# A change to a kernel

A Trainium2 kernel in Tile for eight cores. Each change is traced through the code before it is run; then its result is given, and at the end why.

## The inputs

From the reference program:

~~~python
kernel_name = 'mk_conv_preact_d2_conv_nhwc256_r2_291665'
_drawn_inputs = setup_float32
def setup_float32(seed: int=0):
    np.random.seed(seed)
    _w = jnp.asarray
    def _rec_inputs():
        import jax
        import jax.numpy as jnp
        _gk = jax.random.key(0)
        x = 7.22e-05 + 1 * jax.random.normal(jax.random.fold_in(_gk, 1), (32, 32, 32, 128), jnp.float32)
        return x
    x = _rec_inputs()
    def _L0_conv_setup():
        import jax, jax.numpy as jnp
        import numpy as np
        B, V, H, CIN, S = (32, 32, 32, 128, 128)
        key = jax.random.key(0)
        k1, k2 = jax.random.split(key)
        x = jax.random.normal(k1, (B, V, H, CIN), dtype=jnp.float32)
        accumulators = jax.random.uniform(k2, (V, H, CIN, S), dtype=jnp.float32, minval=0.1, maxval=1.1)
        return {'x': x, 'accumulators': accumulators}
    _L0_conv_all = _L0_conv_setup()
    _L0_conv_in = {k: v for k, v in _L0_conv_all.items() if k in ('accumulators',)}
    del _L0_conv_all
    def _L1_conv_setup():
        import jax, jax.numpy as jnp
        import numpy as np
        NEG_SLOPE = 0.01
        LN_EPS = 1e-05
        L2_EPS = 1e-12
        key = jax.random.key(0)
        ks = jax.random.split(key, 8)
        B, T, N, C = (16, 32, 32, 128)
        local_feat = jax.random.normal(ks[0], (B, T, N, C), dtype=jnp.float32)
        global_feat = jax.random.normal(ks[1], (B, C), dtype=jnp.float32)
        pos = jax.random.normal(ks[2], (B, T * N, 3), dtype=jnp.float32)
        adj_w = jax.random.normal(ks[3], (C, C), dtype=jnp.float32) * (1.0 / np.sqrt(C))
        affine_w = jax.random.normal(ks[4], (C, C), dtype=jnp.float32) * np.sqrt(2.0 / C)
        affine_b = jnp.zeros((C,), dtype=jnp.float32)
        ln_g = jnp.ones((C,), dtype=jnp.float32)
        ln_b = jnp.zeros((C,), dtype=jnp.float32)
        return {'local_feat': local_feat, 'global_feat': global_feat, 'pos': pos, 'adj_w': adj_w, 'affine_w': affine_w, 'affine_b': affine_b, 'ln_g': ln_g, 'ln_b': ln_b}
    _L1_conv_all = _L1_conv_setup()
    _L1_conv_in = {k: v for k, v in _L1_conv_all.items() if k in ('global_feat', 'pos', 'adj_w', 'affine_w', 'affine_b', 'ln_g', 'ln_b')}
    del _L1_conv_all
    return {'x': x, 'L0_conv_accumulators': _L0_conv_in['accumulators'], 'L1_conv_global_feat': _L1_conv_in['global_feat'], 'L1_conv_pos': _L1_conv_in['pos'], 'L1_conv_adj_w': _L1_conv_in['adj_w'], 'L1_conv_affine_w': _L1_conv_in['affine_w'], 'L1_conv_affine_b': _L1_conv_in['affine_b'], 'L1_conv_ln_g': _L1_conv_in['ln_g'], 'L1_conv_ln_b': _L1_conv_in['ln_b']}
def setup_float32(seed=0):
    import zlib
    import numpy as np
    out = dict(_drawn_inputs(seed))
    spreads = {'L1_conv_affine_b': (0.0, 0.1), 'L1_conv_ln_g': (1.0, 0.2), 'L1_conv_ln_b': (0.0, 0.1)}
    factors = {}
    for name, (base, spread) in spreads.items():
        noise = np.random.default_rng([zlib.crc32(name.encode()), seed]).standard_normal(out[name].shape)
        drawn = base * np.exp(spread * noise) if base else spread * noise
        out[name] = jnp.asarray(drawn.astype(out[name].dtype))
    for name, factor in factors.items():
        out[name] = (out[name] * factor).astype(out[name].dtype)
    return out
def setup_inputs():
    return {k: jnp.asarray(v).astype(jnp.bfloat16) for k, v in setup_float32(0).items()}
~~~

## The kernel

This version passes the check below.

~~~python
import numpy as np
from concourse import mybir
import concourse.bass as bass
from concourse.libnrt import PhysicalAddress
from concourse.replica_groups import get_dma_mask_from_physical, logical_to_physical_core_id
BF = mybir.dt.bfloat16
F = mybir.dt.float32
ALU = mybir.AluOpType
ACT = mybir.ActivationFunctionType
AX = mybir.AxisListType
ENG = mybir.EngineType
G8 = [list(range(8))]
LN2 = 0.6931471805599453
def input_shard_spec():
    a = ("core_a", "core_b", "hbm")
    return {
        "x": (None, a, None, None),
        "L0_conv_accumulators": (a, None, None, None),
    }
def kernel(tc, ins, outs):
    nc = tc.nc
    x_d = ins["x"][:, :, :, :]
    acc_d = ins["L0_conv_accumulators"][:, :, :, :]
    out_d = outs[0][:, :, :, :].rearrange("b h w c -> (b h w) c")
    pid = nc.sync.partition_id()
    nc.scalar.preload_act_table_set("natural_log_exp_and_others")
    from contextlib import ExitStack
    es = ExitStack()
    with es:
        const = es.enter_context(tc.sbuf_pool(name="const", bufs=1))
        main = es.enter_context(tc.sbuf_pool(name="main", bufs=1))
        work = es.enter_context(tc.sbuf_pool(name="work", bufs=2))
        epool = es.enter_context(tc.sbuf_pool(name="epool", bufs=4))
        xt = main.tile([128, 32, 128], BF, name="xt")
        xv = x_d.rearrange("b v h c -> (b v) h c")
        for k in range(4):
            nc.sync.dma_start(out=xt[:, 8 * k:8 * k + 8, :], in_=xv[:, 8 * k:8 * k + 8, :])
        accv = acc_d.rearrange("v (q two) (k j) s -> (two k) v q (j s)", two=2, j=2)
        acc = [main.tile([128, 4, 4, 256], BF, name="acc%d" % i) for i in range(4)]
        W = const.tile([128, 128], BF, name="W")
        Aw = const.tile([128, 128], BF, name="Aw")
        vecs = const.tile([128, 3, 128], BF, name="vecs")
        nc.scalar.dma_start(out=W[:], in_=ins["L1_conv_adj_w"][:, :])
        nc.scalar.dma_start(out=Aw[:], in_=ins["L1_conv_affine_w"][:, :])
        for i, n in enumerate(("L1_conv_affine_b", "L1_conv_ln_g", "L1_conv_ln_b")):
            nc.scalar.dma_start(out=vecs[:, i, :], in_=ins[n][:].partition_broadcast(128))
        for i in range(4):
            for v in range(4):
                nc.sync.dma_start(out=acc[i][:, v], in_=accv[:, v, 4 * i:4 * i + 4])
        ident = const.tile([128, 128], BF, name="ident")
        nc.gpsimd.memset(ident[:], 0.0)
        nc.gpsimd.affine_select(out=ident[:], in_=ident[:], compare_op=ALU.not_equal, fill=1.0, base=0,
                                pattern=[[-1, 128]], channel_multiplier=1)
        def block_ones(t, cols, step_p, step_c, width, val):
            nc.gpsimd.memset(t, val)
            nc.gpsimd.affine_select(out=t, in_=t, compare_op=ALU.is_ge, fill=0.0, base=0,
                                    pattern=[[-step_c, cols]], channel_multiplier=step_p)
            nc.gpsimd.affine_select(out=t, in_=t, compare_op=ALU.is_ge, fill=0.0, base=width - 1,
                                    pattern=[[step_c, cols]], channel_multiplier=-step_p)
        bsel = const.tile([128, 32], BF, name="bsel")
        block_ones(bsel[:], 32, 1, 4, 4, 2.0 ** -12)
        bselT = const.tile([32, 128], F, name="bselT")
        nc.gpsimd.memset(bselT[:], 1.0)
        nc.gpsimd.affine_select(out=bselT[:], in_=bselT[:], compare_op=ALU.is_ge, fill=0.0, base=0,
                                pattern=[[1, 128]], channel_multiplier=-4)
        nc.gpsimd.affine_select(out=bselT[:], in_=bselT[:], compare_op=ALU.is_ge, fill=0.0, base=3,
                                pattern=[[-1, 128]], channel_multiplier=4)
        gavg = const.tile([128, 32, 4], F, name="gavg")
        nc.gpsimd.memset(gavg[:], 0.25)
        nc.gpsimd.affine_select(out=gavg[:], in_=gavg[:], compare_op=ALU.is_ge, fill=0.0, base=0,
                                pattern=[[-4, 32], [0, 4]], channel_multiplier=1)
        nc.gpsimd.affine_select(out=gavg[:], in_=gavg[:], compare_op=ALU.is_ge, fill=0.0, base=3,
                                pattern=[[4, 32], [0, 4]], channel_multiplier=-1)
        ones = const.tile([128, 1], BF, name="ones")
        nc.gpsimd.memset(ones[:], 1.0)
        rnb = const.tile([128, 1], F, name="rnb")
        nc.gpsimd.memset(rnb[:], 20 * LN2)
        sb_ = const.tile([128, 1], F, name="sb_")
        nc.gpsimd.memset(sb_[:], -12 * LN2)
        esel = const.tile([128, 32, 64], BF, name="esel")
        nc.gpsimd.tensor_copy(esel[:], ident[:, 0:32].rearrange("p (h o) -> p h o", o=1).broadcast_to([128, 32, 64]))
        e_t = [main.tile([128, 4, 4, 33], BF, name="e%d" % i) for i in range(3)]
        for t in e_t:
            nc.gpsimd.memset(t[:, :, :, 32:33], 1.0)
        rhs2 = const.tile([128, 256], BF, name="rhs2")
        bcB = const.tile([128, 2, 128], BF, name="bcB")
        hs = [main.tile([128, 8, 129], BF, name="hs%d" % i) for i in range(2)]
        for t in hs:
            nc.gpsimd.memset(t[:, :, 128:129], 1.0)
        ps0 = tc.psum_pool(name="ps0", bufs=1)
        with ps0 as ps:
            awt = ps.tile([128, 128], BF, name="awt")
            nc.tensor.transpose(awt[:], Aw[:], ident[:])
            am = const.tile([128, 1], F, name="am")
            nc.vector.tensor_reduce(am[:], awt[:], axis=AX.X, op=ALU.add)
            nc.vector.tensor_scalar(am[:], am[:], 1.0 / 128, None, op0=ALU.mult)
            nc.vector.tensor_scalar(rhs2[:, 0:128], awt[:], am[:], None, op0=ALU.subtract)
            nc.vector.tensor_copy(rhs2[:, 128:256], W[:])
            bm = const.tile([128, 1], F, name="bm")
            nc.vector.tensor_reduce(bm[:], vecs[:, 0, :], axis=AX.X, op=ALU.add)
            nc.vector.tensor_scalar(bm[:], bm[:], 1.0 / 128, None, op0=ALU.mult)
            for i in range(2):
                nc.vector.tensor_scalar(bcB[:, i, :], vecs[:, 0, :], bm[:], None, op0=ALU.subtract)
            x2 = main.tile([128, 32, 128], BF, name="x2")
            s1 = ps.tile([32, 2, 128], F, name="s1")
            s2 = ps.tile([32, 2, 128], F, name="s2")
            xm = main.tile([128, 32, 32], BF, name="xm")
            xm1 = main.tile([128, 32, 32, 2], BF, name="xm1")
            for k in range(4):
                xk = xt[:, 8 * k:8 * k + 8, :]
                x2k = x2[:, 8 * k:8 * k + 8, :]
                nc.vector.tensor_tensor(x2k, xk, xk, op=ALU.mult)
                for h in range(8):
                    f = dict(start=(k == 0 and h == 0), stop=(k == 3 and h == 7), skip_group_check=True)
                    nc.tensor.matmul(s1[:, 0], lhsT=bsel[:], rhs=xt[:, 8 * k + h], **f)
                for h in range(8):
                    f = dict(start=(k == 0 and h == 0), stop=(k == 3 and h == 7), skip_group_check=True)
                    nc.tensor.matmul(s2[:, 0], lhsT=bsel[:], rhs=x2[:, 8 * k + h], **f)
            st = const.tile([32, 64], F, name="st")
            nc.vector.tensor_reduce(st[:, 0:32], s1[:, 0].rearrange("b (g i) -> b g i", i=4), axis=AX.X, op=ALU.add)
            nc.vector.tensor_reduce(st[:, 32:64], s2[:, 0].rearrange("b (g i) -> b g i", i=4), axis=AX.X, op=ALU.add)
            sg = const.tile([32, 8, 64], F, name="sg")
            with tc.collective(replica_groups=G8, shared_outs=[sg[:]], sems=1) as cc:
                inc = cc.remote_dma_broadcast_einops(sg[:], st[:], remote_sem=cc.sems[0], repeat="R p f -> S p R f")
                cc.wait_inc(cc.sems[0], inc, acquire=[sg[:]])
            for k in range(2):
                xk = xt[:, 16 * k:16 * k + 16, :].rearrange("p h (g i) -> p (h g) i", i=4)
                xmk = xm1[:, 16 * k:16 * k + 16].rearrange("p h g i -> p (h g) i")
                nc.vector.tensor_tensor(xmk, xk[:, :, 0:2], xk[:, :, 2:4], op=ALU.max)
                nc.vector.tensor_tensor(xm[:, 16 * k:16 * k + 16].rearrange("p h g -> p (h g)"), xmk[:, :, 0], xmk[:, :, 1], op=ALU.max)
            mv = const.tile([32, 64], F, name="mv")
            nc.vector.tensor_reduce(mv[:], sg.rearrange("b r f -> b f r"), axis=AX.X, op=ALU.add)
            ss = const.tile([32, 64], F, name="ss")
            tmp = const.tile([32, 32], F, name="tmp")
            nc.vector.tensor_tensor(tmp[:], mv[:, 0:32], mv[:, 0:32], op=ALU.mult)
            nc.vector.tensor_tensor(tmp[:], mv[:, 32:64], tmp[:], op=ALU.subtract)
            nc.vector.tensor_scalar(tmp[:], tmp[:], 0.0, 1e-5, op0=ALU.max, op1=ALU.add)
            nc.scalar.activation(tmp[:], tmp[:], ACT.Ln)
            nc.scalar.activation(ss[:, 0:32], tmp[:], ACT.Exp, scale=-0.5)
            nc.vector.scalar_tensor_tensor(ss[:, 32:64], mv[:, 0:32], -1.0, ss[:, 0:32], op0=ALU.mult, op1=ALU.mult)
            sse = ps.tile([128, 64], F, name="sse")
            nc.tensor.matmul(sse[:], lhsT=bselT[:], rhs=ss[:], start=True, stop=True)
            ssc = const.tile([128, 2, 32], BF, name="ssc")
            nc.vector.tensor_copy(ssc[:], sse.rearrange("p (t g) -> p t g", t=2))
            ssx = const.tile([128, 2, 128], BF, name="ssx")
            nc.vector.tensor_copy(ssx.rearrange("p t (g i) -> p (t g) i", i=4),
                                  ssc.rearrange("p t (g i) -> p (t g) i", i=1).broadcast_to([128, 64, 4]))
            nc.vector.tensor_tensor(xm[:], xm[:], ssc[:, 0:1, :].broadcast_to([128, 32, 32]), op=ALU.mult)
            nc.vector.tensor_tensor(xm[:], xm[:], ssc[:, 1:2, :].broadcast_to([128, 32, 32]), op=ALU.add)
            mx = const.tile([128, 128], BF, name="mx")
            nc.gpsimd.memset(mx[:, 32:128], 0.0)
            nc.vector.tensor_reduce(mx[:, 0:32], xm[:], axis=AX.X, op=ALU.max)
            mtp = ps.tile([128, 128], BF, name="mtp")
            nc.tensor.transpose(mtp[:], mx[:], ident[:])
            mT = const.tile([128, 128], BF, name="mT")
            mTn = const.tile([128, 2, 128], BF, name="mTn")
            nc.vector.tensor_copy(mT[:], mtp[:])
            for j in range(2):
                nc.vector.tensor_scalar(mTn[:, j, :], mtp[:], -1.0, None, op0=ALU.mult)
        xs = x2
        Y = main.tile([128, 4, 8, 128], BF, name="Y")
        x1 = [main.tile([128, 8, 128], BF, name="x1_%d" % i) for i in range(4)]
        bst = main.tile([128, 4, 4, 6], F, name="bst")
        def bn(b, ch):
            nc.vector.bn_stats(bst[:, b, ch, :], Y[:, ch].rearrange("p r (b f) -> p r b f", b=4)[:, :, b, :])
        with tc.collective(replica_groups=G8, shared_outs=[Y[:]], sems=4) as cc, \
                tc.psum_pool(name="psL0", bufs=2, reuse_waits="tile") as ps:
            def l0_exp(u):
                ch, u2 = divmod(u, 2)
                if u2 == 0:
                    sl = slice(8 * ch, 8 * ch + 8)
                    nc.vector.tensor_tensor(xs[:, sl, :], xt[:, sl, :], ssx[:, 0:1, :].broadcast_to([128, 8, 128]), op=ALU.mult)
                    nc.vector.tensor_tensor(xs[:, sl, :], xs[:, sl, :], ssx[:, 1:2, :].broadcast_to([128, 8, 128]), op=ALU.add)
                et = e_t[u % 3]
                yp = ps.tile([128, 2, 2, 128], F, name="yp")
                for q in range(2):
                    h0 = 4 * u + 2 * q
                    nc.tensor.matmul(yp[:, q], lhsT=esel[:, h0:h0 + 2, :].rearrange("p h k -> p (h k)"), rhs=mTn[:],
                                     start=(q == 0), stop=False, skip_group_check=True)
                    for j in range(2):
                        nc.tensor.matmul(yp[:, q, j], lhsT=xs[:, h0:h0 + 2, :].rearrange("p h (k j) -> p j (h k)", j=2)[:, j],
                                         rhs=ident[:], start=False, stop=True, skip_group_check=True)
                nc.scalar.activation(et.rearrange("p a v b -> p a b v")[:, :, 0:32, :],
                                     yp.rearrange("p q j (b v) -> p (q j) b v", v=4), ACT.Exp)
            def l0_out(u):
                ch, u2 = divmod(u, 2)
                et = e_t[u % 3]
                pt = ps.tile([128, 2, 512], F, name="pt")
                for q in range(2):
                    for v in range(4):
                        sl0 = (4 * q + v) * 33
                        for j in range(2):
                            for ab in range(2):
                                nc.tensor.matmul(pt[:, ab, sl0:sl0 + 33],
                                                 lhsT=acc[ch][64 * ab:64 * ab + 64, v, 2 * u2 + q, 128 * j:128 * j + 128],
                                                 rhs=et[64 * ab:64 * ab + 64, 2 * q + j, v, :],
                                                 start=(j == 0), stop=(j == 1), skip_group_check=True)
                R = ps.tile([128, 4, 128], F, name="R")
                for hh in range(4):
                    h = 4 * u + hh
                    nc.tensor.matmul(R[:, hh], lhsT=xt[:, h, :], rhs=ident[:], start=(hh == 0), stop=False, skip_group_check=True)
                    nc.tensor.matmul(R[:, hh], lhsT=esel[:, h, 0:1].broadcast_to([128, 128]), rhs=mT[:], start=False, stop=True, skip_group_check=True)
                L = work.tile([128, 4, 4, 33], F, name="L")
                nc.scalar.activation(L.rearrange("p (q a) v b -> p a q (v b)", a=2), pt[:, :, 0:264].rearrange("p a (q f) -> p a q f", q=2), ACT.Ln)
                T = work.tile([128, 4, 4, 32], F, name="T")
                nc.gpsimd.tensor_tensor(T.rearrange("p h v b -> p (h v) b"), L.rearrange("p h v b -> p (h v) b")[:, :, 0:32],
                                        L.rearrange("p h v b -> p (h v) b")[:, :, 32:33].broadcast_to([128, 16, 32]), op=ALU.subtract)
                xo = x1[ch].rearrange("p s (b v j) -> p j v (s b)", b=4, v=4)[:, 4 * u2:4 * u2 + 4]
                nc.vector.tensor_tensor(xo, T[:], R.rearrange("p h (b v) -> p h v b", v=4), op=ALU.add)
                if u2 == 1:
                    inc = cc.remote_dma_broadcast_einops(Y[:, ch], x1[ch][:], remote_sem=cc.sems[ch], rearrange="R P S F -> S P R F")
                    incs.append(inc)
            incs = []
            with tc.manual_schedule(engines={ENG.PE}):
                l0_exp(0)
                for u in range(8):
                    if u < 7:
                        l0_exp(u + 1)
                    l0_out(u)
            for ch in range(4):
                cc.wait_inc(cc.sems[ch], incs[ch], acquire=[Y[:, ch]])
            for b in range(4):
                for ch in range(4):
                    bn(b, ch)
        gat = [main.tile([128, 8, 512], BF, name="gat%d" % i) for i in range(8)]
        obs = [main.tile([128, 4, 128], BF, name="ob%d" % i) for i in range(8)]
        gm = const.tile([128, 4, 4], F, name="gm")
        m2 = const.tile([128, 4, 2], F, name="m2")
        bag = const.tile([128, 4, 2], F, name="bag")
        nmr = const.tile([128, 4], F, name="nmr")
        with tc.collective(replica_groups=G8, shared_outs=[t[:] for t in gat], sems=8) as cc, \
                tc.psum_pool(name="psS", bufs=3, reuse_waits="tile") as psS, \
                tc.psum_pool(name="psU", bufs=2, reuse_waits="tile") as psU, \
                tc.psum_pool(name="psM", bufs=1, reuse_waits="tile") as psM:
            def gn_finish(b0, b1):
                n = b1 - b0
                for b in range(b0, b1):
                    nc.vector.bn_aggr(bag[:, b], bst[:, b])
                nc.vector.tensor_copy(m2[:, b0:b1, 0], bag[:, b0:b1, 0])
                nc.vector.tensor_tensor(m2[:, b0:b1, 1], bag[:, b0:b1, 0], bag[:, b0:b1, 0], op=ALU.mult)
                nc.vector.tensor_tensor(m2[:, b0:b1, 1], m2[:, b0:b1, 1], bag[:, b0:b1, 1], op=ALU.add)
                gp = psM.tile([128, n, 2], F, name="gp", tag="misc")
                nc.tensor.matmul(gp.rearrange("p b t -> p (b t)"), lhsT=gavg.rearrange("p a b -> p (a b)"),
                                 rhs=m2[:, b0:b1, :].rearrange("p b t -> p (b t)"), start=True, stop=True)
                a = slice(b0, b1)
                nc.vector.tensor_copy(gm[:, a, 0:2], gp[:])
                nc.vector.tensor_tensor(gm[:, a, 2], gm[:, a, 0], gm[:, a, 0], op=ALU.mult)
                nc.vector.tensor_tensor(gm[:, a, 2], gm[:, a, 1], gm[:, a, 2], op=ALU.subtract)
                nc.vector.tensor_scalar(gm[:, a, 2], gm[:, a, 2], 0.0, 1e-5, op0=ALU.max, op1=ALU.add)
                nc.scalar.activation(gm[:, a, 3], gm[:, a, 2], ACT.Ln)
                nc.scalar.activation(gm[:, a, 3], gm[:, a, 3], ACT.Exp, scale=-0.5)
                nc.vector.scalar_tensor_tensor(nmr[:, a], gm[:, a, 0], -1.0, gm[:, a, 3], op0=ALU.mult, op1=ALU.mult)
            st_ = [dict() for _ in range(4)]
            def pro_g(b):
                g = work.tile([128, 4, 8, 32], BF, name="g")
                nc.vector.tensor_scalar(g[:], Y.rearrange("p a r (b f) -> p a r b f", b=4)[:, :, :, b, :],
                                        gm[:, b, 3:4], nmr[:, b:b + 1], op0=ALU.mult, op1=ALU.add)
                gf = g.rearrange("p a r f -> p (a r f)")
                g2 = work.tile([128, 1024], BF, name="g2")
                (nc.vector if b == 0 else nc.gpsimd).tensor_tensor(g2[:], gf, gf, op=ALU.mult)
                q = work.tile([128, 8, 128], BF, name="q")
                st_[b].update(gf=gf, g2=g2, q=q)
            def pro_x(b):
                xc = work.tile([128, 8, 128], BF, name="xc")
                for ch in range(4):
                    nc.gpsimd.tensor_copy(xc.rearrange("p j (r v ch) -> p ch r v j", ch=4, v=4)[:, ch],
                                          Y[:, ch].rearrange("p r (b v j) -> p r b v j", b=4, v=4)[:, :, b])
                st_[b].update(xc=xc)
            def pro_n(b):
                nq = psM.tile([128, 8], F, name="nq", tag="misc")
                g2 = st_[b]["g2"]
                for i in range(8):
                    nc.tensor.matmul(nq[:, i:i + 1], lhsT=g2[:, 128 * i:128 * i + 128], rhs=ones[:], start=True, stop=True, skip_group_check=True)
                rn = work.tile([128, 2, 8], F, name="rn")
                nc.vector.tensor_scalar(rn[:, 0], nq[:], 1e-24, None, op0=ALU.max)
                nc.scalar.activation(rn[:, 0], rn[:, 0], ACT.Ln, scale=2.0 ** 40)
                nc.scalar.activation(rn[:, 0], rn[:, 0], ACT.Exp, scale=-0.5, bias=rnb[:])
                nc.vector.tensor_scalar(rn[:, 1], rn[:, 0], 5.0, None, op0=ALU.mult)
                st_[b].update(rn=rn)
            def pro_hq(b, i2):
                hst, gf, q, rn = hs[b % 2], st_[b]["gf"], st_[b]["q"], st_[b]["rn"]
                hq = psM.tile([128, 2, 256], F, name="hq", tag="misc")
                for k in range(2):
                    i = 2 * i2 + k
                    nc.tensor.matmul(hq[:, k], lhsT=gf[:, 128 * i:128 * i + 128], rhs=rhs2[:], start=True, stop=True, skip_group_check=True)
                nc.vector.tensor_tensor(q[:, 2 * i2:2 * i2 + 2, :], hq[:, :, 128:256],
                                        rn[:, 0, 2 * i2:2 * i2 + 2].rearrange("p (i o) -> p i o", o=1).broadcast_to([128, 2, 128]), op=ALU.mult)
                nc.vector.tensor_tensor(hst[:, 2 * i2:2 * i2 + 2, 0:128], hq[:, :, 0:128], bcB[:], op=ALU.add)
            def pro_q(b):
                q = st_[b]["q"]
                qT = psM.tile([128, 8, 128], BF, name="qT", tag="misc")
                for i in range(8):
                    nc.tensor.transpose(qT[:, i], q[:, i], ident[:])
                qn = work.tile([128, 8, 128], BF, name="qn")
                nc.vector.tensor_copy(qn.rearrange("d j (rv ch) -> d ch rv j", ch=4),
                                      qT.rearrange("d (ch a) (r4 f) -> d ch (a r4 f)", ch=4, r4=4).rearrange("d ch (rv j) -> d ch rv j", j=8))
                st_[b].update(qf=qn.rearrange("d j p -> d (j p)"))
            us, Es = {}, {}
            def core_s(k):
                un, i = divmod(k, 8)
                b, hf = divmod(un, 2)
                S = psS.tile([128, 512], F, name="S")
                nc.tensor.matmul(S[:], lhsT=st_[b]["gf"][:, 128 * i:128 * i + 128], rhs=st_[b]["qf"][:, 512 * hf:512 * hf + 512], start=True, stop=True)
                E = epool.tile([128, 512], BF, name="E")
                nc.scalar.activation(E[:], S[:], ACT.Exp, scale=st_[b]["rn"][:, 1, i:i + 1])
                Es[k] = E
            def core_av(k):
                un, i = divmod(k, 8)
                if i == 0:
                    us[un] = psU.tile([128, 2, 512], F, name="u")
                u, E = us[un], Es.pop(k)
                for jj in range(4):
                    c0 = (jj % 2) * 129
                    nc.tensor.matmul(u[:, jj // 2, c0:c0 + 129], lhsT=E[:, 128 * jj:128 * jj + 128], rhs=hs[(un // 2) % 2][:, i, :],
                                     start=(i == 0 and jj % 2 == 0), stop=(i == 7), skip_group_check=True)
            ts_ = {}
            def post_a(un):
                u = us.pop(un)
                u4 = u[:, :, 0:258].rearrange("p a (c f) -> p a c f", c=2)
                sm = work.tile([128, 3, 4], F, name="sm")
                nc.scalar.activation(sm[:, 0].rearrange("p (a c) -> p a c", a=2), u4[:, :, :, 128], ACT.Square, scale=1e-5 ** 0.5)
                ust = work.tile([128, 4, 6], F, name="ust")
                uag = work.tile([128, 4, 2], F, name="uag")
                for jj in range(4):
                    nc.vector.bn_stats(ust[:, jj], u4[:, jj // 2, jj % 2, 0:128])
                for jj in range(4):
                    nc.vector.bn_aggr(uag[:, jj], ust[:, jj])
                nc.vector.tensor_tensor(sm[:, 1], uag[:, :, 1], sm[:, 0], op=ALU.add)
                nc.scalar.activation(sm[:, 2], sm[:, 1], ACT.Ln, scale=2.0 ** -24)
                nc.scalar.activation(sm[:, 2], sm[:, 2], ACT.Exp, scale=-0.5, bias=sb_[:])
                t = work.tile([128, 4, 128], BF, name="t")
                nc.vector.tensor_tensor(t.rearrange("p (a c) f -> p a c f", a=2), u4[:, :, :, 0:128],
                                        sm[:, 2].rearrange("p (a c o) -> p a c o", a=2, o=1).broadcast_to([128, 2, 2, 128]), op=ALU.mult)
                nc.gpsimd.tensor_tensor(t[:], t[:], vecs[:, 1:2, :].broadcast_to([128, 4, 128]), op=ALU.mult)
                nc.gpsimd.tensor_tensor(t[:], t[:], vecs[:, 2:3, :].broadcast_to([128, 4, 128]), op=ALU.add)
                t2 = work.tile([128, 4, 128], BF, name="t2")
                nc.vector.scalar_tensor_tensor(t2[:], t[:], 0.01, t[:], op0=ALU.mult, op1=ALU.max)
                ts_[un] = t2
            def post_b(un):
                b, hf = divmod(un, 2)
                t2 = ts_.pop(un)
                ym = psM.tile([128, 4, 128], BF, name="ym", tag="misc")
                for jj in range(4):
                    nc.tensor.transpose(ym[:, jj], st_[b]["xc"][:, 4 * hf + jj], ident[:])
                nc.vector.tensor_tensor(obs[un][:], t2[:], ym[:], op=ALU.add)
            def send(un):
                b, hf = divmod(un, 2)
                obf = obs[un].rearrange("p j c -> p (j c)")
                for arm in tc.SwitchCoreId([ENG.Pool], n=128):
                    r = arm.logical % 8
                    root = arm.logical - r
                    d = logical_to_physical_core_id(root, 0)
                    if r == 0:
                        if un == 0:
                            cc.wait_entry_barrier(synchronizes=[t_[:] for t_ in gat])
                        n_inc = sum(bin(get_dma_mask_from_physical(logical_to_physical_core_id(root + k, 0), d)).count("1") for k in range(1, 8))
                        cc.wait_inc(cc.sems[un], n_inc, acquire=[gat[un][:]])
                    else:
                        dst = PhysicalAddress.from_phys(d)
                        cc.remote_dma(gat[un][:, r, :], obf, remote_sem=cc.sems[un], pid=dst.pnc, routing_id=dst.rid,
                                      dma_engine_mask=get_dma_mask_from_physical(arm.pa.phys, d))
                ov = out_d.rearrange("(r b p f) c -> p r b (f c)", r=8, b=4, f=8)[:, :, b, 512 * hf:512 * hf + 512]
                nc.sync.dma_start(out=ov[:, 0], in_=obf, cond=(pid == 0))
                nc.sync.dma_start(out=ov[:, 1:8], in_=gat[un][:, 1:8], cond=(pid == 0))
            inj = {}
            def at(k, f, *a):
                inj.setdefault(k, []).append((f, a))
            for b in range(1, 4):
                o = 16 * (b - 1)
                at(o + 2, pro_g, b)
                at(o + 3, pro_x, b)
                at(o + 5, pro_n, b)
                for i2 in range(4):
                    at(o + 7 + i2, pro_hq, b, i2)
                at(o + 11, pro_q, b)
            for un in range(8):
                o = 8 * (un + 1)
                at(o, post_a, un)
                at(o + 4, post_b, un)
                at(o + 6, send, un)
            with tc.manual_schedule(engines={ENG.PE}):
                gn_finish(0, 1)
                pro_g(0)
                pro_n(0)
                for i2 in range(4):
                    pro_hq(0, i2)
                pro_q(0)
                pro_x(0)
                core_s(0)
                core_s(1)
                gn_finish(1, 4)
                for k in range(64):
                    if k + 2 < 64:
                        core_s(k + 2)
                    for f, a in inj.pop(k, ()):
                        f(*a)
                    core_av(k)
                for k in sorted(inj):
                    for f, a in inj[k]:
                        f(*a)
~~~

## The check

Each version is built for the chip and then run in the instruction-level simulator with its race detector on. The run must end, and the outputs must be finite and agree with the reference within bounds. A version can fail by a data race, a semaphore race, a deadlock, NaN or inf, wrong values, a read of memory that it has not written, or a refusal by the build. The simulator fills memory that was never written with NaN and refuses most reads of bytes that still belong to an earlier tile. Tile gives a tile its slot at its first write; tiles of one tag take their slots in the order in which the code first writes them, while other ready work may be reordered; a deadlock over slots is found when the kernel is built.

## Change 1, to the kernel above

~~~diff
--- before.py
+++ after.py
@@ -40,17 +40,14 @@
         W = const.tile([128, 128], BF, name="W")
         Aw = const.tile([128, 128], BF, name="Aw")
         vecs = const.tile([128, 3, 128], BF, name="vecs")
-        nc.scalar.dma_start(out=W[:], in_=ins["L1_conv_adj_w"][:, :])
-        nc.scalar.dma_start(out=Aw[:], in_=ins["L1_conv_affine_w"][:, :])
+        nc.sync.dma_start(out=W[:], in_=ins["L1_conv_adj_w"][:, :])
+        nc.sync.dma_start(out=Aw[:], in_=ins["L1_conv_affine_w"][:, :])
         for i, n in enumerate(("L1_conv_affine_b", "L1_conv_ln_g", "L1_conv_ln_b")):
-            nc.scalar.dma_start(out=vecs[:, i, :], in_=ins[n][:].partition_broadcast(128))
+            nc.sync.dma_start(out=vecs[:, i, :], in_=ins[n][:].partition_broadcast(128))
+        acc_loads = []
         for i in range(4):
             for v in range(4):
-                nc.sync.dma_start(out=acc[i][:, v], in_=accv[:, v, 4 * i:4 * i + 4])
-        ident = const.tile([128, 128], BF, name="ident")
-        nc.gpsimd.memset(ident[:], 0.0)
-        nc.gpsimd.affine_select(out=ident[:], in_=ident[:], compare_op=ALU.not_equal, fill=1.0, base=0,
-                                pattern=[[-1, 128]], channel_multiplier=1)
+                acc_loads.append(nc.sync.dma_start(out=acc[i][:, v], in_=accv[:, v, 4 * i:4 * i + 4]))
         def block_ones(t, cols, step_p, step_c, width, val):
             nc.gpsimd.memset(t, val)
             nc.gpsimd.affine_select(out=t, in_=t, compare_op=ALU.is_ge, fill=0.0, base=0,
@@ -59,6 +56,10 @@
                                     pattern=[[step_c, cols]], channel_multiplier=-step_p)
         bsel = const.tile([128, 32], BF, name="bsel")
         block_ones(bsel[:], 32, 1, 4, 4, 2.0 ** -12)
+        ident = const.tile([128, 128], BF, name="ident")
+        nc.gpsimd.memset(ident[:], 0.0)
+        nc.gpsimd.affine_select(out=ident[:], in_=ident[:], compare_op=ALU.not_equal, fill=1.0, base=0,
+                                pattern=[[-1, 128]], channel_multiplier=1)
         bselT = const.tile([32, 128], F, name="bselT")
         nc.gpsimd.memset(bselT[:], 1.0)
         nc.gpsimd.affine_select(out=bselT[:], in_=bselT[:], compare_op=ALU.is_ge, fill=0.0, base=0,
@@ -78,7 +79,9 @@
         sb_ = const.tile([128, 1], F, name="sb_")
         nc.gpsimd.memset(sb_[:], -12 * LN2)
         esel = const.tile([128, 32, 64], BF, name="esel")
-        nc.gpsimd.tensor_copy(esel[:], ident[:, 0:32].rearrange("p (h o) -> p h o", o=1).broadcast_to([128, 32, 64]))
+        nid = const.tile([128, 32], BF, name="nid")
+        nc.gpsimd.tensor_scalar(nid[:], ident[:, 0:32], -1.0, None, op0=ALU.mult)
+        nc.gpsimd.tensor_copy(esel[:], nid[:].rearrange("p (h o) -> p h o", o=1).broadcast_to([128, 32, 64]))
         e_t = [main.tile([128, 4, 4, 33], BF, name="e%d" % i) for i in range(3)]
         for t in e_t:
             nc.gpsimd.memset(t[:, :, :, 32:33], 1.0)
@@ -87,20 +90,27 @@
         hs = [main.tile([128, 8, 129], BF, name="hs%d" % i) for i in range(2)]
         for t in hs:
             nc.gpsimd.memset(t[:, :, 128:129], 1.0)
+        zt = const.tile([128, 512], BF, name="zt")
+        nc.vector.memset(zt[:], 0.0)
+        def warm(pool, n, **kw):
+            d = pool.tile([128, 512], F, name="warm", **kw)
+            for _ in range(n):
+                nc.tensor.matmul(d[:], lhsT=zt[:, 0:128], rhs=zt[:], start=True, stop=True, skip_group_check=True)
+        mxs = [const.tile([128, 128], BF, name="mx%d" % i) for i in range(2)]
+        mTs = [const.tile([128, 128], BF, name="mT%d" % i) for i in range(2)]
+        for t in mxs:
+            nc.gpsimd.memset(t[:], 0.0)
+        MR = [slice(0, 8), slice(8, 32)]
+        xs = main.tile([128, 32, 128], BF, name="xs")
+        def xs_scale(ch):
+            sl = slice(8 * ch, 8 * ch + 8)
+            nc.vector.tensor_tensor(xs[:, sl, :], xt[:, sl, :], ssx[:, 0:1, :].broadcast_to([128, 8, 128]), op=ALU.mult)
+        def xs_shift(ch):
+            sl = slice(8 * ch, 8 * ch + 8)
+            nc.vector.tensor_tensor(xs[:, sl, :], xs[:, sl, :], ssx[:, 1:2, :].broadcast_to([128, 8, 128]), op=ALU.add)
         ps0 = tc.psum_pool(name="ps0", bufs=1)
-        with ps0 as ps:
-            awt = ps.tile([128, 128], BF, name="awt")
-            nc.tensor.transpose(awt[:], Aw[:], ident[:])
-            am = const.tile([128, 1], F, name="am")
-            nc.vector.tensor_reduce(am[:], awt[:], axis=AX.X, op=ALU.add)
-            nc.vector.tensor_scalar(am[:], am[:], 1.0 / 128, None, op0=ALU.mult)
-            nc.vector.tensor_scalar(rhs2[:, 0:128], awt[:], am[:], None, op0=ALU.subtract)
-            nc.vector.tensor_copy(rhs2[:, 128:256], W[:])
-            bm = const.tile([128, 1], F, name="bm")
-            nc.vector.tensor_reduce(bm[:], vecs[:, 0, :], axis=AX.X, op=ALU.add)
-            nc.vector.tensor_scalar(bm[:], bm[:], 1.0 / 128, None, op0=ALU.mult)
-            for i in range(2):
-                nc.vector.tensor_scalar(bcB[:, i, :], vecs[:, 0, :], bm[:], None, op0=ALU.subtract)
+        with ps0 as ps, tc.manual_schedule(engines={ENG.PE, ENG.DVE}):
+            warm(ps, 6)
             x2 = main.tile([128, 32, 128], BF, name="x2")
             s1 = ps.tile([32, 2, 128], F, name="s1")
             s2 = ps.tile([32, 2, 128], F, name="s2")
@@ -119,6 +129,7 @@
             st = const.tile([32, 64], F, name="st")
             nc.vector.tensor_reduce(st[:, 0:32], s1[:, 0].rearrange("b (g i) -> b g i", i=4), axis=AX.X, op=ALU.add)
             nc.vector.tensor_reduce(st[:, 32:64], s2[:, 0].rearrange("b (g i) -> b g i", i=4), axis=AX.X, op=ALU.add)
+            warm(ps, 12)
             sg = const.tile([32, 8, 64], F, name="sg")
             with tc.collective(replica_groups=G8, shared_outs=[sg[:]], sems=1) as cc:
                 inc = cc.remote_dma_broadcast_einops(sg[:], st[:], remote_sem=cc.sems[0], repeat="R p f -> S p R f")
@@ -129,7 +140,9 @@
                 nc.vector.tensor_tensor(xmk, xk[:, :, 0:2], xk[:, :, 2:4], op=ALU.max)
                 nc.vector.tensor_tensor(xm[:, 16 * k:16 * k + 16].rearrange("p h g -> p (h g)"), xmk[:, :, 0], xmk[:, :, 1], op=ALU.max)
             mv = const.tile([32, 64], F, name="mv")
-            nc.vector.tensor_reduce(mv[:], sg.rearrange("b r f -> b f r"), axis=AX.X, op=ALU.add)
+            red = nc.vector.tensor_reduce(mv[:], sg.rearrange("b r f -> b f r"), axis=AX.X, op=ALU.add)
+            for d in acc_loads[4:]:
+                tc.add_manual_dep(d.ins, red.ins.name, mybir.DependencyInfo(mybir.DependencyClass.Sync, mybir.DependencyReason.DATA))
             ss = const.tile([32, 64], F, name="ss")
             tmp = const.tile([32, 32], F, name="tmp")
             nc.vector.tensor_tensor(tmp[:], mv[:, 0:32], mv[:, 0:32], op=ALU.mult)
@@ -145,19 +158,23 @@
             ssx = const.tile([128, 2, 128], BF, name="ssx")
             nc.vector.tensor_copy(ssx.rearrange("p t (g i) -> p (t g) i", i=4),
                                   ssc.rearrange("p t (g i) -> p (t g) i", i=1).broadcast_to([128, 64, 4]))
-            nc.vector.tensor_tensor(xm[:], xm[:], ssc[:, 0:1, :].broadcast_to([128, 32, 32]), op=ALU.mult)
-            nc.vector.tensor_tensor(xm[:], xm[:], ssc[:, 1:2, :].broadcast_to([128, 32, 32]), op=ALU.add)
-            mx = const.tile([128, 128], BF, name="mx")
-            nc.gpsimd.memset(mx[:, 32:128], 0.0)
-            nc.vector.tensor_reduce(mx[:, 0:32], xm[:], axis=AX.X, op=ALU.max)
-            mtp = ps.tile([128, 128], BF, name="mtp")
-            nc.tensor.transpose(mtp[:], mx[:], ident[:])
-            mT = const.tile([128, 128], BF, name="mT")
-            mTn = const.tile([128, 2, 128], BF, name="mTn")
-            nc.vector.tensor_copy(mT[:], mtp[:])
-            for j in range(2):
-                nc.vector.tensor_scalar(mTn[:, j, :], mtp[:], -1.0, None, op0=ALU.mult)
-        xs = x2
+            def m_part(i):
+                x_ = xm[:, MR[i], :]
+                n = MR[i].stop - MR[i].start
+                nc.vector.tensor_tensor(x_, x_, ssc[:, 0:1, :].broadcast_to([128, n, 32]), op=ALU.mult)
+                nc.vector.tensor_tensor(x_, x_, ssc[:, 1:2, :].broadcast_to([128, n, 32]), op=ALU.add)
+                nc.vector.tensor_reduce(mxs[i][:, MR[i]], x_, axis=AX.X, op=ALU.max)
+                mtp = ps.tile([128, 128], BF, name="mtp%d" % i)
+                nc.tensor.transpose(mtp[:], mxs[i][:], ident[:])
+                return mtp
+            mtp = m_part(0)
+            xs_scale(0)
+            nc.vector.tensor_copy(mTs[0][:], mtp[:])
+            xs_shift(0)
+            mtp = m_part(1)
+            xs_scale(1)
+            nc.vector.tensor_copy(mTs[1][:], mtp[:])
+            xs_shift(1)
         Y = main.tile([128, 4, 8, 128], BF, name="Y")
         x1 = [main.tile([128, 8, 128], BF, name="x1_%d" % i) for i in range(4)]
         bst = main.tile([128, 4, 4, 6], F, name="bst")
@@ -167,15 +184,14 @@
                 tc.psum_pool(name="psL0", bufs=2, reuse_waits="tile") as ps:
             def l0_exp(u):
                 ch, u2 = divmod(u, 2)
-                if u2 == 0:
-                    sl = slice(8 * ch, 8 * ch + 8)
-                    nc.vector.tensor_tensor(xs[:, sl, :], xt[:, sl, :], ssx[:, 0:1, :].broadcast_to([128, 8, 128]), op=ALU.mult)
-                    nc.vector.tensor_tensor(xs[:, sl, :], xs[:, sl, :], ssx[:, 1:2, :].broadcast_to([128, 8, 128]), op=ALU.add)
+                if u2 == 0 and ch > 1:
+                    xs_scale(ch)
+                    xs_shift(ch)
                 et = e_t[u % 3]
                 yp = ps.tile([128, 2, 2, 128], F, name="yp")
                 for q in range(2):
                     h0 = 4 * u + 2 * q
-                    nc.tensor.matmul(yp[:, q], lhsT=esel[:, h0:h0 + 2, :].rearrange("p h k -> p (h k)"), rhs=mTn[:],
+                    nc.tensor.matmul(yp[:, q], lhsT=esel[:, h0:h0 + 2, :].rearrange("p h k -> p (h k)"), rhs=mTs[min(ch, 1)].rearrange("p (o f) -> p o f", o=1).broadcast_to([128, 2, 128]),
                                      start=(q == 0), stop=False, skip_group_check=True)
                     for j in range(2):
                         nc.tensor.matmul(yp[:, q, j], lhsT=xs[:, h0:h0 + 2, :].rearrange("p h (k j) -> p j (h k)", j=2)[:, j],
@@ -199,7 +215,7 @@
                 for hh in range(4):
                     h = 4 * u + hh
                     nc.tensor.matmul(R[:, hh], lhsT=xt[:, h, :], rhs=ident[:], start=(hh == 0), stop=False, skip_group_check=True)
-                    nc.tensor.matmul(R[:, hh], lhsT=esel[:, h, 0:1].broadcast_to([128, 128]), rhs=mT[:], start=False, stop=True, skip_group_check=True)
+                    nc.tensor.matmul(R[:, hh], lhsT=ident[:, h:h + 1].broadcast_to([128, 128]), rhs=mTs[min(ch, 1)][:], start=False, stop=True, skip_group_check=True)
                 L = work.tile([128, 4, 4, 33], F, name="L")
                 nc.scalar.activation(L.rearrange("p (q a) v b -> p a q (v b)", a=2), pt[:, :, 0:264].rearrange("p a (q f) -> p a q f", q=2), ACT.Ln)
                 T = work.tile([128, 4, 4, 32], F, name="T")
@@ -211,17 +227,35 @@
                     inc = cc.remote_dma_broadcast_einops(Y[:, ch], x1[ch][:], remote_sem=cc.sems[ch], rearrange="R P S F -> S P R F")
                     incs.append(inc)
             incs = []
-            with tc.manual_schedule(engines={ENG.PE}):
+            def arrived(ch):
+                cc.wait_inc(cc.sems[ch], incs[ch], acquire=[Y[:, ch]])
+            with tc.manual_schedule(engines={ENG.PE, ENG.DVE}):
                 l0_exp(0)
+                awt = ps.tile([128, 2, 512], BF, name="awt", tag="pt")
+                nc.tensor.transpose(awt[:, 0, 0:128], Aw[:], ident[:])
+                am = const.tile([128, 1], F, name="am")
+                nc.vector.tensor_reduce(am[:], awt[:, 0, 0:128], axis=AX.X, op=ALU.add)
+                nc.vector.tensor_scalar(am[:], am[:], 1.0 / 128, None, op0=ALU.mult)
+                nc.vector.tensor_scalar(rhs2[:, 0:128], awt[:, 0, 0:128], am[:], None, op0=ALU.subtract)
+                nc.vector.tensor_copy(rhs2[:, 128:256], W[:])
+                bm = const.tile([128, 1], F, name="bm")
+                nc.vector.tensor_reduce(bm[:], vecs[:, 0, :], axis=AX.X, op=ALU.add)
+                nc.vector.tensor_scalar(bm[:], bm[:], 1.0 / 128, None, op0=ALU.mult)
+                for i in range(2):
+                    nc.vector.tensor_scalar(bcB[:, i, :], vecs[:, 0, :], bm[:], None, op0=ALU.subtract)
                 for u in range(8):
                     if u < 7:
                         l0_exp(u + 1)
                     l0_out(u)
-            for ch in range(4):
-                cc.wait_inc(cc.sems[ch], incs[ch], acquire=[Y[:, ch]])
-            for b in range(4):
-                for ch in range(4):
-                    bn(b, ch)
+                    if u in (4, 6):
+                        arrived(u // 2 - 2)
+                        for b in range(4):
+                            bn(b, u // 2 - 2)
+                arrived(2)
+                for b in range(4):
+                    bn(b, 2)
+                arrived(3)
+                bn(0, 3)
         gat = [main.tile([128, 8, 512], BF, name="gat%d" % i) for i in range(8)]
         obs = [main.tile([128, 4, 128], BF, name="ob%d" % i) for i in range(8)]
         gm = const.tile([128, 4, 4], F, name="gm")
@@ -261,9 +295,9 @@
                 q = work.tile([128, 8, 128], BF, name="q")
                 st_[b].update(gf=gf, g2=g2, q=q)
             def pro_x(b):
-                xc = work.tile([128, 8, 128], BF, name="xc")
+                xc = work.tile([128, 1024], BF, name="xc")
                 for ch in range(4):
-                    nc.gpsimd.tensor_copy(xc.rearrange("p j (r v ch) -> p ch r v j", ch=4, v=4)[:, ch],
+                    nc.vector.tensor_copy(xc.rearrange("p (r v ch j) -> p ch r v j", ch=4, v=4, j=8)[:, ch],
                                           Y[:, ch].rearrange("p r (b v j) -> p r b v j", b=4, v=4)[:, :, b])
                 st_[b].update(xc=xc)
             def pro_n(b):
@@ -328,20 +362,23 @@
                 nc.vector.tensor_tensor(sm[:, 1], uag[:, :, 1], sm[:, 0], op=ALU.add)
                 nc.scalar.activation(sm[:, 2], sm[:, 1], ACT.Ln, scale=2.0 ** -24)
                 nc.scalar.activation(sm[:, 2], sm[:, 2], ACT.Exp, scale=-0.5, bias=sb_[:])
+                ts_[un] = (u4, sm)
+            def post_t(un):
+                u4, sm = ts_[un]
                 t = work.tile([128, 4, 128], BF, name="t")
                 nc.vector.tensor_tensor(t.rearrange("p (a c) f -> p a c f", a=2), u4[:, :, :, 0:128],
                                         sm[:, 2].rearrange("p (a c o) -> p a c o", a=2, o=1).broadcast_to([128, 2, 2, 128]), op=ALU.mult)
                 nc.gpsimd.tensor_tensor(t[:], t[:], vecs[:, 1:2, :].broadcast_to([128, 4, 128]), op=ALU.mult)
                 nc.gpsimd.tensor_tensor(t[:], t[:], vecs[:, 2:3, :].broadcast_to([128, 4, 128]), op=ALU.add)
+                ts_[un] = t
+            def post_b(un):
+                b, hf = divmod(un, 2)
+                t = ts_.pop(un)
                 t2 = work.tile([128, 4, 128], BF, name="t2")
                 nc.vector.scalar_tensor_tensor(t2[:], t[:], 0.01, t[:], op0=ALU.mult, op1=ALU.max)
-                ts_[un] = t2
-            def post_b(un):
-                b, hf = divmod(un, 2)
-                t2 = ts_.pop(un)
                 ym = psM.tile([128, 4, 128], BF, name="ym", tag="misc")
                 for jj in range(4):
-                    nc.tensor.transpose(ym[:, jj], st_[b]["xc"][:, 4 * hf + jj], ident[:])
+                    nc.tensor.transpose(ym[:, jj], st_[b]["xc"].rearrange("p (t j) -> p j t", j=8)[:, 4 * hf + jj], ident[:])
                 nc.vector.tensor_tensor(obs[un][:], t2[:], ym[:], op=ALU.add)
             def send(un):
                 b, hf = divmod(un, 2)
@@ -367,18 +404,21 @@
                 inj.setdefault(k, []).append((f, a))
             for b in range(1, 4):
                 o = 16 * (b - 1)
-                at(o + 2, pro_g, b)
+                at(o + 1, pro_g, b)
                 at(o + 3, pro_x, b)
-                at(o + 5, pro_n, b)
-                for i2 in range(4):
-                    at(o + 7 + i2, pro_hq, b, i2)
-                at(o + 11, pro_q, b)
+                at(o + 4, pro_n, b)
+                at(o + 5, pro_hq, b, 0)
+                at(o + 6, pro_hq, b, 1)
+                at(o + 7, pro_hq, b, 2)
+                at(o + 8, pro_hq, b, 3)
+                at(o + 10, pro_q, b)
             for un in range(8):
                 o = 8 * (un + 1)
                 at(o, post_a, un)
-                at(o + 4, post_b, un)
+                at(o + 2, post_t, un)
+                at(o + 5, post_b, un)
                 at(o + 6, send, un)
-            with tc.manual_schedule(engines={ENG.PE}):
+            with tc.manual_schedule(engines={ENG.PE, ENG.DVE}):
                 gn_finish(0, 1)
                 pro_g(0)
                 pro_n(0)
@@ -388,6 +428,8 @@
                 pro_x(0)
                 core_s(0)
                 core_s(1)
+                for b in range(1, 4):
+                    bn(b, 3)
                 gn_finish(1, 4)
                 for k in range(64):
                     if k + 2 < 64:
~~~

### Trace

1. Hunks in order.
 - W, Aw and vecs loads move to the sync queue; `acc_loads` collects the 16 acc loads; ident moves below bsel.
 - `nid` is the negated ident, and esel is now a copy of nid.
 - New tiles: `zt` [128,512] BF, `mxs`, `mTs` (two each), `xs` 8192 B per partition; helpers `warm`, `xs_scale`, `xs_shift`.
 - ps0: manual order for PE and DVE, a `warm` bank, awt moved out, `mtp0`/`mtp1`.
 - Manual dependencies tie `acc_loads[4:]` to `red`.
 - `m_part` splits the maxima over heads 0:8 and 8:32.
 - psL0: mTs broadcast as rhs, awt under tag "pt", `arrived(ch)` and bn interleaved, PE and DVE manual.
 - pro_x: xc becomes flat [128,1024] and its copy goes from gpsimd to vector.
 - post_a splits into post_a, post_t, post_b; injection offsets change; the last section becomes manual on PE and DVE; bn(1..3, 3) moves there.

2. Signs. yp was `esel * mTn` = ident·(−m); it is now (−ident)·m, the same. R used `esel[:, h, 0:1]`, which would be negative now, but the new line reads `ident[:, h:h + 1]`, so +m remains. `mTs[min(ch, 1)]`: u=0,1 use heads 0..7, the columns that `mxs[0]` fills; u=2..7 use heads 8..31 from `mxs[1]`. The other columns are zeroed by `nc.gpsimd.memset(t[:], 0.0)`. Values agree.

3. PSUM. ps0 has warm, s1, s2, sse, mtp0, mtp1: 6 banks of 8. psL0: yp 1, pt 2, R 1, times 2 = 8; awt is [128,2,512] BF = 2048 B and fits inside a pt slot. awt takes the first pt slot and is read to the end (`rhs2[:, 0:128]`) before l0_out(1) needs that slot again, and both engines follow the written order. The last section is 3 + 4 + 1 = 8. No overflow.

4. SBUF, in bytes per partition, small tiles rounded to 32. const: 13760, with esel 4096, sg 2048, zt 1024 and mxs plus mTs 1024 among them. main: xt 8192, acc 32768, e 3168, hs 4160, xs 8192, x2 8192, xm 2048, xm1 4096, Y 8192, x1 8192, bst 384, gat 65536, obs 8192 = 161312. work: 2 × (L 2112 + T, g, g2, q, xc, qn at 2048 each + t, t2 at 1024 each + rn 64 + sm 64 + ust 96 + uag 32) = 2 × 16704 = 33408. epool 4096. The sum is 212576. The Trainium skill gives 224 KiB less a 16 KiB descriptor scratch, 212992. It fits by 416 B, under that rounding; any further builder reserve is not printed.

5. Does the manual dependency create a cycle? `red` needs sg, hence st, s1, s2 and xt. None of these needs an acc load. Whichever way the edge points, loads 4..15 and red can be ordered, and the first acc use comes later in l0_out. No cycle.

6. `arrived(u // 2 - 2)`: u=4 gives ch 0, u=6 gives ch 1; `incs[0]` was appended at u=1 and `incs[1]` at u=3. Each channel has its own semaphore, and bn(b, ch) reads only `Y[:, ch]`, the acquired part. bn(0,3) runs before gn_finish(0,1); bn(1..3,3) runs before gn_finish(1,4). All bst entries exist when read.

7. xc layout. The write is at ((r v ch)·8 + j), 8·4·4·8 = 1024 elements. post_b reads `"p (t j) -> p j t"`, t = 128 with a step of 8. That is the element set the old `xc[:, j]` held. Both operands of the copy are in SBUF and of shape [128,8,4,8]; it is legal on the Vector engine.

8. u in PSUM is now held by post_t: post_a(un) at 8(un+1), post_t at +2. The slot is wanted again by core_av(8(un+2)). The release comes 6 trips before that. `sm`, two slots, is also read by post_t before post_a(un+2). Clear.

9. g, qn, hs: pro_g(2) at k=17 reuses the slot of g(0), last read by core_s(15), issued in trip 13. pro_hq(2,0) at k=21 writes hs[0], last read by core_av(15). pro_q(2) is at k=26. All are later than the last readers.

10. xc, two slots, with its first write now in the fixed DVE order. xc(0) is written before the loop, xc(1) at k=3, xc(2) by pro_x(2) at o=16, k=19. xc(0) is read by post_b(0) at 8+5=13 and post_b(1) at 16+5=21. So the first write of xc(2) stands in trip 19 while xc(0) still has a reader in trip 21. Can DVE pass over it? The block is `tc.manual_schedule(engines={ENG.PE, ENG.DVE})` and the copy is `nc.vector.tensor_copy`, so DVE's stream halts there until xc(0) is released.

11. Can PE reach the transposes of post_b(1) meanwhile? In trip 20 `at(o + 4, pro_n, b)` has PE write nq in psM tag "misc", which has one slot. That slot is freed only after DVE's `nc.vector.tensor_scalar(rn[:, 0], nq[:], ...)`, which comes after pro_x(2) in DVE order. In trip 21 the b loop registered pro_hq(2,0) before the un loop registered post_b(1), so PE next writes hq, also "misc", and cannot get the slot. Behind it stands post_b(1). Even were ym first, it too is tagged "misc" and needs the same slot.

12. The ring is: DVE at xc(2) waits for the release of xc(0); that needs PE's post_b(1) transposes; PE waits at hq for the release of nq; that needs DVE's read, queued behind xc(2). The old code had post_b(1) at k=20, also after pro_x(2) at 19, yet the copy was on gpsimd, outside the fixed order, and DVE was not manual, so DVE could read nq while Pool's copy waited. Both freedoms are gone. The same shape recurs at pro_x(3), k=35, against post_b(3), k=37.

13. Weighing. The SBUF margin is thin yet positive on the printed numbers, and no value or semaphore fault was found. The xc cycle depends on no timing: both engine orders and both slot counts are fixed in the text. Expected result: a slot deadlock, found when the kernel is built.

Verdict before the run: it deadlocks (chance of passing: 4 in 100).

### Result

The version deadlocked.

~~~text
concourse.bass_interp.DeadlockException: Deadlock detected!
Tile xc_1366 (needed by I-1367, InstTensorCopy from kernel.py::300) is waiting for a slot of tag 'xc' (without tag= or offset=, a tile's tag is its name) of pool 'work' (bufs=2); all of that tag's slots are held by xc_923, xc_988.
Tile hq_1401 (needed by I-1402, InstMatmult from kernel.py::319) is waiting for a slot of tag 'misc' of pool 'psM' (bufs=1); all of that tag's slots are held by nq_1379.
If the tiles on a line above must be live at the same time, raise bufs= for their tag or give some of them another tag.
Core 0, ins I-1368, InstTensorCopy from kernel.py::300 deadlocked waiting for instruction I-1367, InstTensorCopy from kernel.py::300 to start in instruction I-1368
Core 0, ins I-1369, InstTensorCopy from kernel.py::300 deadlocked waiting for instruction I-1368, InstTensorCopy from kernel.py::300 to start in instruction I-1369
Core 0, ins I-1389, InstTensorScalarPtr from kernel.py::309 deadlocked waiting for instruction I-1370, InstTensorCopy from kernel.py::300 to start in instruction I-1389
Core 0, ins I-1390, InstActivation from kernel.py::310 deadlocked waiting for instruction I-1389, InstTensorScalarPtr from kernel.py::309 to complete in instruction I-1390
Core 0, ins I-1391, InstActivation from kernel.py::311 deadlocked waiting for instruction I-1390, InstActivation from kernel.py::310 to complete in instruction I-1391
Core 0, ins I-1392, InstTensorScalarPtr from kernel.py::312 deadlocked waiting for instruction I-1391, InstActivation from kernel.py::311 to complete in instruction I-1392
Core 0, ins I-1392, InstTensorScalarPtr from kernel.py::312 deadlocked waiting for instruction I-1389, InstTensorScalarPtr from kernel.py::309 to start in instruction I-1392
Core 0, ins I-1403, InstMatmult from kernel.py::319 deadlocked waiting for instruction I-1402, InstMatmult from kernel.py::319 to start in instruction I-1403
Core 0, ins I-1404, InstTensorTensor from kernels/tile_own_0f400390d8
~~~

## Trying a fix

Steps 10 to 12 found it: xc_1366 is xc(2), held off by xc_923 and xc_988; hq_1401 is pro_hq(2,0), held off by nq_1379, whose DVE reader I-1389 stands behind I-1370. A repair must place `pro_x` after the post_b(1) transposes in both orders; the thin SBUF margin rules out a third slot.

~~~diff
--- before.py
+++ after.py
@@ -406,5 +406,5 @@
                 o = 16 * (b - 1)
                 at(o + 1, pro_g, b)
-                at(o + 3, pro_x, b)
+                at(o + 6, pro_x, b)
                 at(o + 4, pro_n, b)
                 at(o + 5, pro_hq, b, 0)
~~~

`pro_x(2)` moves to trip 22 and `pro_x(3)` to 38, after post_b(1) in 21 and post_b(3) in 37. DVE then reads nq and hq before it waits for the xc slot, so PE reaches the transposes. The first reads of the new xc stand in trips 29 and 45. No space is added. What remains is the thin SBUF margin and any race that the build deadlock hid; the other slot tags came out clear in the count. Chance of passing: 85 in 100.

The patched version passed the check.

The run confirms that moving `pro_x` by three trips cures the cycle, and that this allocation fits; the patched version was not run on a chip. The forecast's "trips 29 and 45" is false: xc(2) is first read by `post_b(4)` in trip 45, xc(3) by `post_b(6)` in trip 61. Its claim that a repair must place `pro_x` after the transposes is too strong: by the code, `post_b(1)` ahead of `pro_n(2)` in PE's order, as in the old offsets, also opens the ring; that is untested. The copy loses three trips of lead. Reusing `x2` for `xs`, as before the change, would instead make room for a third slot.

## Why change 1 failed

The deciding rule comes from the code: with both engines in a fixed order, a write that reuses a slot must not stand ahead of work that the old tile's last reader needs. Before the change the copy was on gpsimd and DVE was free. `post_b(1)` in trip 16+4=20 also preceded `pro_n(2)` in trip 16+5=21, so that `nq` could not bar the transposes.

On a chip. The build stops while the instructions are being ordered, so no program exists and nothing reaches a chip.

The trace in hindsight. Steps 10 to 12 decided it. Recounted, the trips 19, 20 and 21 hold, as do 35 and 37 for the recurrence, which the patched version removes too: its `pro_x(3)` stands in trip 38.

Step 12 gives only part of why the old code was safe. It names the freedom of DVE to read `nq` while Pool's copy waited, but the order of PE alone was enough there: `pro_n(2)` was at k=21, after `post_b(1)` at k=20 in PE's order, so that `nq` could not bar the transposes. The trace missed that the new offsets swap the two. The ring that it finds in the new code is right.

The sums of step 4 recount to 13760, 161312, 33408 and 4096, in all 212576 bytes. The patched version changes no tile and passed, so the allocation fits; the exact margin is printed by no run.

To carry over. When a change puts a rotating tile's writer on an engine with a fixed order, or moves it or the old tile's last reader in such an order, compare the trip of the write that reuses a slot with the trip of the old tile's last reader. Then check whether the other fixed engine can reach that reader without something queued behind the blocked write, such as the release of a one-slot tag.
